# A change to a kernel

A Trainium2 kernel in Tile. Each change is traced through the code before it is run; then its result is given, and at the end why.

## The inputs

From the reference program:

~~~python
kernel_name = 'mk_adj_resnorm_d4_adj_256_c5a1b3'
~~~

The reference program's inputs, by name, type and shape:

~~~text
x: float32 [3327, 256]
adj: float32 [3327, 3327]
L0_gnn_W: float32 [256, 512]
L1_gnn_gcn_w: float32 [256, 256]
L1_gnn_gcn_b: float32 [256]
L1_gnn_ln_g: float32 [256]
L1_gnn_ln_b: float32 [256]
L1_gnn_w_in: float32 [256, 1024]
L1_gnn_conv_w: float32 [512, 4]
L1_gnn_conv_b: float32 [512]
L1_gnn_w_xp: float32 [512, 48]
L1_gnn_w_dt: float32 [16, 512]
L1_gnn_b_dt: float32 [512]
L1_gnn_A_log: float32 [512, 16]
L1_gnn_D_skip: float32 [512]
L1_gnn_w_out: float32 [512, 256]
L2_gnn_W: float32 [256, 256]
L2_gnn_attn_src: float32 [1, 256]
L2_gnn_attn_dst: float32 [1, 256]
L3_gnn_W1: float32 [64, 256]
L3_gnn_W2: float32 [64, 64]
L3_gnn_W3: float32 [64, 256]
L3_gnn_U1: float32 [2, 256, 256]
L3_gnn_U2: float32 [2, 256, 256]
L3_gnn_ln_g: float32 [256]
L3_gnn_ln_b: float32 [256]
~~~

## The kernel

This version passes the check below. Parts that the changes do not touch are left out, as marked.

~~~python
import math
from contextlib import ExitStack
import concourse.bass as bass
import concourse.tile as tile
from concourse import mybir
from concourse.masks import make_identity
from concourse._compat import with_exitstack
F32 = mybir.dt.float32
BF16 = mybir.dt.bfloat16
I32 = mybir.dt.int32
AF = mybir.ActivationFunctionType
ALU = mybir.AluOpType
AX = mybir.AxisListType
PSUM = bass.MemoryType.PSUM
DRAM = bass.MemoryType.DRAM
P = 128
D = 256
EPS = 1e-5
JH = 13
J0 = 4
JC = 9
WC = 512
DI = 512
NG = DI // P
DS = 16
DTR = 16
DA = 64
BIG = 40.0
TOP_P = 0.9
NEG = -1e30
SEG = 128
RP0, RPT = 6, 6
UNDER = 24.0
HUGE = 1e38
J3 = 5
DL = 3
KC = 416
@with_exitstack
def gnn_kernel(ctx: ExitStack, tc: tile.TileContext, n: int, a: dict, out: bass.AP):
    nc = tc.nc
    nt = -(-n // P)
    npad = nt * P
    consts = ctx.enter_context(tc.tile_pool(name="consts", bufs=1))
    keep = ctx.enter_context(tc.tile_pool(name="keep", bufs=1))
    small = ctx.enter_context(tc.tile_pool(name="small", bufs=4))
    ident = consts.tile([P, P], F32, name="ident")
    make_identity(nc, ident)
    eps_t = consts.tile([P, 1], F32, name="eps_t")
    nc.vector.memset(eps_t, EPS)
    rdeg = consts.tile([P, nt], F32, name="rdeg")
    X = keep.tile([P, nt, D], F32, name="X")
    F = keep.tile([P, nt, D + 1], F32, name="F")
    col = keep.tile([P, nt, 2], F32, name="col")
    def load(pool, name):
        t = pool.tile(list(a[name].shape), F32, name=name)
        nc.sync.dma_start(t, a[name])
        return t
    def load_row(pool, name):
        src = a[name]
        t = pool.tile([P, D], F32, name=name)
        nc.sync.dma_start(t, bass.AP(tensor=src.tensor, offset=src.offset, ap=[[0, P], [1, D]]))
        return t
    def rstd_of(dst, var):
        std = small.tile([P, var.shape[1]], F32, name="std")
        nc.scalar.activation(std, var, AF.Sqrt, bias=eps_t)
        nc.vector.reciprocal(dst, std)
    def stats(mv, y):
        st = small.tile([P, 6], F32, name="bnst")
        nc.vector.bn_stats(st, y)
        nc.vector.bn_aggr(mv, st)
    def standardize(dst, y, mean, rstd):
        nc.vector.tensor_scalar(dst, y, mean, rstd, op0=ALU.subtract, op1=ALU.mult)
    def layernorm(dst, y):
        mv = small.tile([P, 2], F32, name="mv")
        stats(mv, y)
        rs = small.tile([P, 1], F32, name="rs")
        rstd_of(rs, mv[:, 1:2])
        standardize(dst, y, mv[:, 0:1], rs)
    def transposed(pool, psum, src, name):
        pt = psum.tile([P, D // P, P], F32, name="ps")
        for k in range(D // P):
            nc.tensor.transpose(pt[:, k, :], src[:, k * P:(k + 1) * P], ident)
        t = pool.tile([P, D // P, P], F32, name=name)
        nc.scalar.copy(t, pt)
        return t
    def aggregate(atp, psum, it, rhs, cols, jh=JH, source=None):
        acc = psum.tile([P, cols], F32, name="acc")
        for j0 in range(0, nt, jh):
            m = min(jh, nt - j0)
            if source is not None:
                nc.sync.dma_start(rhs[:, j0:j0 + m, :D], source[:, j0:j0 + m, :])
            at = atp.tile([P, jh, P], F32, name="at")
            nc.sync.dma_start(at[:, :m, :], a["adjT"][it][:, j0:j0 + m, :])
            for j in range(m):
                nc.tensor.matmul(acc, at[:, j, :], rhs[:, j0 + j, :],
                                 start=(j0 + j == 0), stop=(j0 + j == nt - 1))
        return acc
    def attend(pool, psum, w, rhs):
        acc = psum.tile([P, D], F32, name="acc")
        for j0 in range(0, nt, 4):
            m = min(4, nt - j0)
            pt = psum.tile([P, 4, P], F32, name="ps")
            for j in range(m):
                nc.tensor.transpose(pt[:, j, :], w[:, (j0 + j) * P:(j0 + j + 1) * P], ident)
            wt = pool.tile([P, 4, P], F32, name="wt", bufs=3)
# ... lines 106 to 110 left out
    wkq = [keep.tile([P, 2, 2 * DA], F32, name=f"wkq{h}") for h in range(2)]
    def projections(wpool, psum):
# ... lines 113 to 116 left out
        for k in range(2):
            pt = psum.tile([DA, P], F32, name="ps")
            nc.tensor.transpose(pt, w1[:, k, :], ident)
            wt = wpool.tile([DA, P], F32, name=f"w1t{k}")
            nc.scalar.copy(wt, pt)
            pw = psum.tile([P, DA], F32, name="ps")
            nc.tensor.matmul(pw, wt, w2, start=True, stop=True)
            for h in range(2):
                nc.scalar.copy(wkq[h][:, k, (1 - h) * DA:(2 - h) * DA], pw)
    with tc.tile_pool(name="l1b", bufs=1) as wpool, tc.tile_pool(name="l1at", bufs=2) as l1at:
        X0 = F[:, :, :D]
        with tc.tile_pool(name="l0", bufs=1) as pool, tc.tile_pool(name="l0w", bufs=2) as work, \
                tc.tile_pool(name="l0at", bufs=4) as atp, \
                tc.tile_pool(name="l0p", bufs=2, space=PSUM) as psum:
            xa = pool.tile([P, nt, D + 1], F32, name="xa")
            nc.vector.memset(xa[:, :, D:], 1.0)
            for it in range(nt):
                if it:
                    acc = aggregate(atp, psum, it, xa, D + 1)
                else:
                    acc = aggregate(atp, psum, it, xa, D + 1, J0, a["x"])
                    w0 = load(pool, "w0")
                xt = work.tile([P, D // P, P], F32, name="xt")
                nc.sync.dma_start(xt, a["xT"][:, :, it * P:(it + 1) * P])
                deg = small.tile([P, 1], F32, name="deg")
                nc.vector.tensor_scalar_add(deg, acc[:, D:D + 1], 1.0)
                nc.vector.reciprocal(rdeg[:, it:it + 1], deg)
                m = work.tile([P, D], F32, name="m")
                nc.vector.tensor_scalar_mul(m, acc[:, :D], rdeg[:, it:it + 1])
                mt = transposed(work, psum, m, "mt")
                po = psum.tile([P, D], F32, name="po")
# ... lines 148 to 150 left out
                y = work.tile([P, D], F32, name="y")
# ... lines 152 to 155 left out
        with tc.tile_pool(name="l1aw", bufs=1) as cwork, tc.tile_pool(name="l1c", bufs=2) as ch, \
                tc.tile_pool(name="l1t", bufs=3) as tmp, tc.tile_pool(name="l1s", bufs=2) as work, \
                tc.tile_pool(name="l1y", bufs=1, space=PSUM) as ypsum, \
                tc.tile_pool(name="l1p", bufs=2, space=PSUM) as psum, \
                tc.tile_pool(name="l1q", bufs=1, space=PSUM) as cpsum:
            def scratch():
                return tmp.tile([P, NG, 3 + WC], F32, name="t")
            gw = load(wpool, "gcn_w")
            w_dt = wpool.tile([6 * DS + DTR, DI], F32, name="w_dt")
# ... lines 165 to 167 left out
            def by_channel(name):
                t = wpool.tile([P, D // P], F32, name=name)
                nc.sync.dma_start(t, bass.AP(tensor=a[name].tensor, offset=a[name].offset, ap=[[1, P], [P, D // P]]))
                return t
# ... lines 172 to 176 left out
            carry = wpool.tile([P, DS, NG], F32, name="carry")
            nc.vector.memset(carry, 0.0)
            last = wpool.tile([P, NG, 3], F32, name="last")
            nc.vector.memset(last, 0.0)
            BC = 2 * DS
            w_sp = wpool.tile([P, NG, 3 * BC + DTR], F32, name="w_sp")
            nc.sync.dma_start(w_dt[3 * BC:, :], a["w_dt"])
            three = wpool.tile([3 * BC, BC], BF16, name="three")
# ... lines 185 to 188 left out
            wg = wpool.tile([P, 2, D + 2], F32, name="wg")
# ... lines 190 to 197 left out
            mhalf = wpool.tile([P, 4], F32, name="mhalf")
            nc.vector.memset(mhalf, -0.5)
            ends = []
            while not ends or ends[-1] < npad:
                prev = ends[-1] if ends else 0
                ends.append(min(npad, prev + min(WC, (len(ends) + 1) * P)))
            nch = len(ends)
            starts = [0] + ends[:-1]
            hTs, us, szs, splits = {}, {}, {}, {}
            def power(rs, var):
                nc.gpsimd.tensor_scalar(rs, var, EPS, None, op0=ALU.add)
                nc.gpsimd.tensor_tensor(rs, rs, mhalf[:, :var.shape[1]], op=ALU.pow)
            def convolve():
                rest = []
                full = 0
                for it in range(nt):
                    cb = cpsum.tile([P, 2, D], F32, name="cb")
                    acc, tp = cb[:, 0, :], cb[:, 1, :]
                    for j in range(nt):
                        if j % JC == 0:
                            m = min(JC, nt - j)
                            at = l1at.tile([P, JC, P], F32, name="at")
# ... lines 220 to 225 left out
                    m = cwork.tile([P, D], F32, name="m")
# ... lines 227 to 233 left out
                    mt = cwork.tile([P, D], F32, name="m")
                    nc.scalar.copy(mt, tp)
                    for k in range(2):
                        nc.tensor.matmul(acc, mt[:, k * P:(k + 1) * P], gw[:, k, :], start=(k == 0), stop=False)
                    nc.tensor.matmul(acc, one, gb, start=False, stop=True)
                    h = cwork.tile([P, D], F32, name="hn")
                    nc.scalar.activation(h, acc, AF.Relu)
                    rs = small.tile([P, 1], F32, name="rs")
                    nb = small.tile([P, 1], F32, name="nb")
                    def measure(h=h, rs=rs, nb=nb):
                        mv = small.tile([P, 2], F32, name="mv")
                        stats(mv, h)
                        power(rs, mv[:, 1:2])
                        nc.gpsimd.tensor_scalar(nb, mv[:, 0:1], rs, -1.0, op0=ALU.mult, op1=ALU.mult)
                    def norm(h=h, rs=rs, nb=nb):
                        tc.keep_in_program_order(nc.scalar.activation(h, h, AF.Identity, scale=rs, bias=nb))
                    def turn(it=it, h=h):
                        c = next(x for x in range(nch) if it * P < ends[x])
                        i = it * P - starts[c]
                        if i == 0:
                            hTs[c] = ch.tile([P, D // P, WC], F32, name="hT")
                        pt = psum.tile([P, WC], F32, name="ps")
                        for k in range(2):
                            nc.tensor.transpose(pt[:, k * P:(k + 1) * P], h[:, k * P:(k + 1) * P], ident)
                        for k in range(2):
                            nc.scalar.activation(hTs[c][:, k, i:i + P], pt[:, k * P:(k + 1) * P], AF.Identity,
                                                 scale=g1[:, k:k + 1], bias=b1[:, k:k + 1])
# ... lines 261 to 272 left out
            def pump(steps=1, tiles=0):
                nonlocal done
                while steps > 0 or done < min(tiles, nt):
                    t = next(stream, None)
                    if t is None:
                        return values()
                    done, steps = t, steps - 1
            def values():
# ... lines 281 to 285 left out
                pt = psum.tile([P, WC], F32, name="ps")
                for k in range(2):
                    nc.tensor.transpose(pt[:, k * P:(k + 1) * P], X[:, it, k * P:(k + 1) * P], ident)
                xt = cwork.tile([P, D], F32, name="m")
                nc.scalar.copy(xt, pt[:, :D])
                po = psum.tile([P, WC], F32, name="ps")
# ... lines 292 to 297 left out
            def project(c, g, w):
                ps = psum.tile([P, WC], F32, name="ps")
                for k in range(2):
                    nc.tensor.matmul(ps[:, :w], w_in[:, k, g * P:(g + 1) * P], hTs[c][:, k, :w],
                                     start=(k == 0), stop=(k == 1))
                return ps[:, :w]
            def head(c):
                w = ends[c] - starts[c]
                xc = scratch()
                nc.gpsimd.tensor_copy(xc[:, :, :3], last)
                u = us[c] = ch.tile([P, NG, WC], F32, name="u", bufs=1)[:, :, :w]
                for g in range(NG + 1):
# ... lines 310 to 318 left out
                    if g < NG:
                        yield None
                nc.gpsimd.tensor_copy(last, xc[:, :, w:w + 3])
                yield None
                nc.scalar.activation(u, u, AF.Silu)
                ps = psum.tile([P, WC], F32, name="ps")
# ... lines 325 to 327 left out
                parts = splits[c] = ch.tile([3 * BC, WC], BF16, name="parts")[:, :w]
# ... lines 329 to 337 left out
                for g in range(NG):
                    ps = psum.tile([P, WC], F32, name="ps")
                    nc.tensor.matmul(ps[:, :w], w_dt[3 * BC:, g * P:(g + 1) * P], left[3 * BC:],
                                     start=True, stop=True)
                    nc.scalar.activation(v[:, g, :], ps[:, :w], AF.Identity, bias=b_dt[:, g:g + 1])
                    nc.scalar.activation(e[:, g, :], ps[:, :w], AF.Abs, bias=b_dt[:, g:g + 1])
# ... lines 344 to 354 left out
                dt = ch.tile([P, NG, WC], F32, name="dt", bufs=1)[:, :, :w]
                nc.vector.scalar_tensor_tensor(dt, v, 0.0, e1, op0=ALU.max, op1=ALU.add)
                du = ch.tile([P, NG, WC], F32, name="du", bufs=1)[:, :, :w]
# ... lines 358 to 361 left out
            def gate_input(c, g):
                w = us[c].shape[2]
                if g == 0:
                    szs[c] = ch.tile([P, NG, WC], F32, name="sz", bufs=1)[:, :, :w]
                nc.scalar.copy(szs[c][:, g, :], project(c, NG + g, w))
            dAs, dbs = ([cwork.tile([P, NG * (1 + WC)], F32, name=f"{x}{i}") for i in range(2)] for x in ("dA", "db"))
            def by_group(t, w):
                return t[:, :NG * (1 + w)].rearrange("p (g w) -> p g w", g=NG)
            def row(c, s):
                parts = splits[c]
                w = parts.shape[1]
                pb = psum.tile([P, WC], F32, name="ps")[:, :w]
                with tc.high_priority():
                    nc.tensor.matmul(pb, three[:, s:s + 1].to_broadcast([3 * BC, P]), parts, start=True, stop=True)
                B = work.tile([P, 1, WC], F32, name="row", bufs=2)[:, :, :w]
                with tc.high_priority():
                    nc.scalar.copy(B[:, 0, :], pb)
                return B
            def decay(x, s):
                c, dt, du = x
                w = dt.shape[2]
                dA, db = (by_group(x[s % 2], w) for x in (dAs, dbs))
                if s < 2 and (c == 0 or w != ends[c - 1] - starts[c - 1]):
                    nc.gpsimd.memset(dA[:, :, 0:1], 0.0)
                nc.gpsimd.tensor_copy(db[:, :, 0], carry[:, s, :])
                for g in range(NG):
                    nc.scalar.activation(dA[:, g, 1:], dt[:, g, :], AF.Exp, scale=A[:, g, s:s + 1])
            def feed(x, s, B):
                du = x[2]
                w = du.shape[2]
                nc.vector.tensor_mul(by_group(dbs[s % 2], w)[:, :, 1:], du, B.to_broadcast([P, NG, w]))
            def scan(x, s):
                w = x[2].shape[2]
                h = work.tile([P, NG * (1 + WC)], F32, name="h")
                m = NG * (1 + w)
                nc.vector.tensor_tensor_scan(h[:, :m], dAs[s % 2][:, :m], dbs[s % 2][:, :m],
                                             initial=0.0, op0=ALU.mult, op1=ALU.add)
                h = by_group(h, w)
                nc.gpsimd.tensor_copy(carry[:, s, :], h[:, :, w])
                return h[:, :, 1:]
            def reader(x, s):
                parts = splits[x[0]]
                w = parts.shape[1]
                C = cpsum.tile([P, 1, WC], F32, name="C")[:, :, :w]
                nc.tensor.matmul(C[:, 0, :], three[:, DS + s:DS + s + 1].to_broadcast([3 * BC, P]), parts,
                                 start=True, stop=True)
                return C
            def gate(c, ys):
                sz = szs[c]
                for g in range(NG):
                    nc.vector.tensor_mul(sz[:, g, :], ys[g][:, :sz.shape[2]], sz[:, g, :])
            def back(c):
                sz = szs[c]
                m = sz.shape[2] // P
                mv = small.tile([P, WC // P, 2], F32, name="mvc")
                for i in range(m):
                    it = starts[c] // P + i
                    po = psum.tile([P, WC], F32, name="ps")[:, :D]
# ... lines 420 to 422 left out
                    nc.vector.tensor_add(X[:, it, :], X0[:, it, :], po)
                    stats(mv[:, i, :], X[:, it, :])
                rs = small.tile([P, WC // P], F32, name="rsc")
                power(rs[:, :m], mv[:, :m, 1])
                nb = small.tile([P, WC // P], F32, name="nbc")
                nc.gpsimd.tensor_tensor(nb[:, :m], mv[:, :m, 0], rs[:, :m], op=ALU.mult)
                nc.gpsimd.tensor_scalar(nb[:, :m], nb[:, :m], -1.0, None, op0=ALU.mult)
                yield
                for i in range(m):
                    it = starts[c] // P + i
                    x = nc.scalar.activation(X[:, it, :], X[:, it, :], AF.Identity, scale=rs[:, i:i + 1], bias=nb[:, i:i + 1])
                    if i == 0:
                        tc.keep_in_program_order(x)
# ... lines 436 to 447 left out
            C = reader(x, 0)
            ys = ahead = None
            for c in range(nch):
                w = us[c].shape[2]
                for s in range(DS):
# ... lines 453 to 467 left out
                    if nxt:
                        C = reader(*nxt)
                    if s == 0:
                        ys = [ypsum.tile([P, WC], F32, name=f"y{g}") for g in range(NG)]
                        for g in range(NG):
                            nc.tensor.matmul(ys[g][:, :w], ident, us[c][:, g, :], start=True, stop=False)
                    for g in range(NG):
                        nc.tensor.matmul(ys[g][:, :w], ident, h[:, g, :], start=False, stop=(s == DS - 1))
                    if s == 0 and c:
                        tail = back(c - 1)
                    if s in (0, 4) and c:
                        next(tail)
                    if 2 <= s < 2 + NG:
                        gate_input(c, s - 2)
                    if s == 8:
                        nc.scalar.activation(szs[c], szs[c], AF.Silu)
                    if c or s % 4 < 3:
                        pump()
                    if DS - 13 <= s < DS - 1 and c + 1 < nch:
                        if s == DS - 13:
                            pump(steps=0, tiles=ends[c + 1] // P)
                            ahead = head(c + 1)
                        y = next(ahead)
                if c + 1 < nch:
                    x = y
# ... lines 493 to 495 left out
            while valued < nt:
                values()
    half = nt // 2 * P
    nseg = npad // SEG
    with tc.tile_pool(name="l3", bufs=1) as pool, tc.tile_pool(name="l3d", bufs=1, space=DRAM) as dram:
        kT = [pool.tile([2 * DA, half], F32, name=f"kT{p}") for p in range(2)]
        qd = [dram.tile([nt, 2 * DA, P], F32, name=f"qd{p}") for p in range(2)]
        mhalf = pool.tile([P, 1], F32, name="mhalf")
        nc.vector.memset(mhalf, -0.5)
        def power(rs, mv):
            nc.gpsimd.tensor_scalar(rs, mv[:, 1:2], EPS, None, op0=ALU.add)
            nc.gpsimd.tensor_tensor(rs, rs, mhalf, op=ALU.pow)
        def key_and_query(work, ps, p, it, xt):
            h, j = divmod(it * P, half)
            for k in range(2):
                nc.tensor.matmul(ps, wkq[h][:, k, :], xt[:, k, :], start=(k == 0), stop=(k == 1))
            key, query = (slice(x * DA, (x + 1) * DA) for x in (h, 1 - h))
            nc.scalar.copy(kT[p][key, j:j + P], ps[key, :])
            q = work.tile([2 * DA, P], F32, name="q")
            nc.scalar.copy(q[query, :], ps[query, :])
            for x in (0, DA):
                nc.sync.dma_start(qd[p][it, x:x + DA, :], q[query, :])
        def layer2_any():
            with tc.tile_pool(name="l2", bufs=1) as pool, tc.tile_pool(name="l2w", bufs=2) as work, \
                    tc.tile_pool(name="l2p", bufs=3, space=PSUM) as psum:
                wg = load(pool, "gat_w")
                asr, ads = (load_row(pool, x) for x in ("attn_src", "attn_dst"))
                H = F[:, :, :D]
                src = pool.tile([P, npad], F32, name="src")
                mv_all = pool.tile([P, nt, 2], F32, name="mv_all")
                rs_all = pool.tile([P, nt], F32, name="rs_all")
                for it in range(nt):
                    xt = transposed(work, psum, X[:, it, :], "xt")
                    po = psum.tile([P, D], F32, name="acc")
# ... lines 530 to 532 left out
                    for k, v in enumerate((asr, ads)):
                        scr = work.tile([P, D], F32, name="scr")
                        nc.vector.scalar_tensor_tensor(scr, H[:, it, :], 1.0, v, op0=ALU.mult, op1=ALU.mult,
                                                       accum_out=col[:, it, k:k + 1])
                for j0 in range(0, nt, 4):
                    m = min(4, nt - j0)
                    pt = psum.tile([P, 4, P], F32, name="ps")
# ... lines 540 to 542 left out
                for it in range(nt):
                    ad = work.tile([P, n], F32, name="ad", bufs=1)
                    nc.sync.dma_start(ad, a["adj"][it * P:(it + 1) * P, :])
                    s = work.tile([P, npad], F32, name="s")
                    if npad > n:
                        nc.vector.memset(s[:, n:], 0.0)
                    sn = s[:, :n]
# ... lines 550 to 552 left out
                    neg = small.tile([P, 1], F32, name="neg")
# ... lines 554 to 556 left out
                    den = small.tile([P, 1], F32, name="den")
# ... lines 558 to 561 left out
                    o = work.tile([P, D], F32, name="o")
                    nc.vector.tensor_scalar_mul(o, acc, den)
                    ex = work.tile([P, D], F32, name="ex")
# ... lines 565 to 572 left out
                for it in range(nt):
                    xt = transposed(work, psum, X[:, it, :], "xt")
                    key_and_query(work, psum.tile([P, P], F32, name="ps"), 0, it, xt)
        with tc.tile_pool(name="l2c", bufs=1) as cpool:
            fit = cpool.tile([1, 1], I32, name="fit")
            with tc.tile_pool(name="l2a", bufs=1) as wpool, \
                    tc.tile_pool(name="l2p", bufs=3, space=PSUM) as psum:
                big = wpool.tile([P, nt, 2], F32, name="big")
                nc.scalar.activation(big, col, AF.Abs)
                m = wpool.tile([P, 2], F32, name="m")
                nc.vector.reduce_max(m, big.rearrange("p t k -> p k t"), axis=AX.X)
                pm = psum.tile([2, P], F32, name="ps")
                nc.tensor.transpose(pm, m, ident)
                m2 = wpool.tile([2, 1], F32, name="m2")
                nc.vector.reduce_max(m2, pm, axis=AX.X)
                one = wpool.tile([2, 1], F32, name="one")
                nc.vector.memset(one, 1.0)
                ps = psum.tile([1, 1], F32, name="ps")
                nc.tensor.matmul(ps, m2, one, start=True, stop=True)
                f = wpool.tile([1, 1], F32, name="f")
                nc.vector.tensor_scalar(f, ps, BIG, None, op0=ALU.is_le)
                nc.vector.tensor_copy(fit, f)
                q = cpool.tile([P, nt], F32, name="q")
                nc.scalar.activation(q, col[:, :, 0], AF.Exp, scale=0.8)
                eps = cpool.tile([P, nt], F32, name="eps")
                nc.scalar.activation(eps, col[:, :, 1], AF.Exp, scale=-1.0)
                nc.vector.tensor_scalar_mul(eps, eps, 1e-8)
                r = cpool.tile([P, npad], F32, name="r")
                for j0 in range(0, nt, 4):
                    m = min(4, nt - j0)
                    pt = psum.tile([P, 4, P], F32, name="ps")
# ... lines 604 to 607 left out
            def layer2():
                with tc.tile_pool(name="l2", bufs=1) as pool, tc.tile_pool(name="l2w", bufs=2) as work, \
                        tc.tile_pool(name="l2at", bufs=5) as atp, \
                        tc.tile_pool(name="l2p", bufs=3, space=PSUM) as psum:
                    def project(it):
                        xt = transposed(work, psum, X[:, it, :], "xt")
                        key_and_query(work, psum.tile([P, P], F32, name="ps"), 0, it, xt)
                    for it in range(nt):
                        acc = psum.tile([P, D + 1], F32, name="acc")
                        for j0 in range(0, nt, JH):
                            m = min(JH, nt - j0)
                            at = atp.tile([P, JH, P], F32, name="at")
                            nc.sync.dma_start(at[:, :m, :], a["adjT"][it][:, j0:j0 + m, :])
                            w = work.tile([P, JH, P], F32, name="w", bufs=1)
# ... lines 622 to 631 left out
                        den = small.tile([P, 1], F32, name="den")
                        nc.vector.tensor_add(den, acc[:, D:], eps[:, it:it + 1])
                        nc.vector.reciprocal(den, den)
                        ex = work.tile([P, D], F32, name="ex")
                        nc.vector.tensor_scalar(ex, acc[:, :D], den, 0.0, op0=ALU.mult, op1=ALU.min)
                        nc.scalar.activation(ex, ex, AF.Exp)
                        o = work.tile([P, D], F32, name="o")
# ... lines 639 to 641 left out
                        mv = small.tile([P, 2], F32, name="mv")
                        stats(mv, o)
                        rs = small.tile([P, 1], F32, name="rs")
                        power(rs, mv)
                        nc.gpsimd.tensor_scalar(X[:, it, :], o, mv[:, 0:1], rs, op0=ALU.subtract, op1=ALU.mult)
                    project(nt - 1)
            with tc.If(nc.values_load(fit[0:1, 0:1]) > 0) as small_scores:
# ... lines 649 to 651 left out
        sd = dram.tile([nt, P, D], F32, name="sd")
        u1, u2 = (load(pool, x) for x in ("U1", "U2"))
        g3, b3 = (load_row(pool, x) for x in ("ln3_g", "ln3_b"))
        ones = pool.tile([P, 8 * max(RP0, RPT)], F32, name="ones")
        nc.vector.memset(ones, 1.0)
        count = pool.tile([P, 8], F32, name="count")
        for k in range(8):
            nc.vector.memset(count[:, k:k + 1], k)
        valid = pool.tile([P, 1], F32, name="valid")
        if npad > n:
            nc.vector.reduce_sum(valid, ident[:, P - (npad - n):], axis=AX.X)
            nc.vector.tensor_scalar(valid, valid, -1.0, 1.0, op0=ALU.mult, op1=ALU.add)
        else:
            nc.vector.memset(valid, 1.0)
        Y = F[:, :, :D]
        G = pool.tile([P, nt, D], F32, name="G")
        tots, vs, kepts = ([pool.tile([P, nt], F32, name=f"{x}{p}") for p in range(2)] for x in ("tot", "v", "kept"))
        def in_order(op):
            return lambda *x, **k: tc.keep_in_program_order(op(*x, **k))
        def scores(work, psum, p, q, e):
            copy = in_order(nc.scalar.copy) if p else nc.scalar.copy
            if npad > n:
                nc.gpsimd.memset(e[:, n:], NEG)
            halves = e.rearrange("p (h c) -> p h c", h=2)
            for c0 in range(0, half, KC):
                pl = psum.tile([P, 2, 512], F32, name="sc", bufs=1)
                ws = [min(KC, n - c0 - h * half) for h in range(2)]
                with tc.high_priority():
                    for h, w in enumerate(ws):
                        k = slice(h * DA, (h + 1) * DA)
                        nc.tensor.matmul(pl[:, h, :w], q[k, :], kT[p][k, c0:c0 + w], start=True, stop=True)
                if ws[0] == ws[1]:
                    copy(halves[:, :, c0:c0 + ws[0]], pl[:, :, :ws[0]])
# ... lines 685 to 688 left out
        def aggregated(atp, psum, it, rhs, each=J3):
            acc = psum.tile([P, D], F32, name="acc")
            for j0 in range(0, nt, J3):
                m = min(J3, nt - j0)
                at = atp.tile([P, J3, P], F32, name="at")
                nc.sync.dma_start(at[:, :m, :], a["adjT"][it][:, j0:j0 + m, :])
                for j in range(m):
                    nc.tensor.matmul(acc, at[:, j, :], rhs[:, j0 + j, :],
                                     start=(j0 + j == 0), stop=(j0 + j == nt - 1))
                    if (j0 + j) % each == each - 1 or j0 + j == nt - 1:
                        yield None
            yield acc
        def diffused(work, atp, psum, p, it, out, each=J3):
            rd = rdeg[:, it:it + 1]
            t = work.tile([P, D], F32, name="t")
            nc.gpsimd.tensor_scalar(t, (Y if p else X)[:, it, :], rd, None, op0=ALU.mult)
            if p:
                s = work.tile([P, D], F32, name="s")
                nc.sync.dma_start(s, sd[it])
                nc.gpsimd.tensor_tensor(t, t, s, op=ALU.add)
            for acc in aggregated(atp, psum, it, Y if p else X, each):
                if acc is None:
                    yield
            d = work.tile([P, D], F32, name="xf", bufs=DL + 2)
            nc.vector.scalar_tensor_tensor(d, acc, rd, t, op0=ALU.mult, op1=ALU.add)
            out.append(d)
        def attended(work, psum, e, rhs, tp=2, copy=nc.scalar.copy):
            acc = psum.tile([P, D], F32, name="acc")
            for j0 in range(0, nt, 4):
                m = min(4, nt - j0)
                pt = psum.tile([P, 4, P], F32, name="tp", bufs=tp)
                for j in range(m):
                    nc.tensor.transpose(pt[:, j, :], e[:, (j0 + j) * P:(j0 + j + 1) * P], ident)
                wt = work.tile([P, 4, P], F32, name="wt", bufs=3)
# ... lines 723 to 728 left out
        def last_of(steps):
            *_, x = steps
            return x
        def segment_tops(cand, z, m=nseg):
            for s in range(m):
                nc.vector.max(cand[:, s * 8:(s + 1) * 8], z[:, s * SEG:(s + 1) * SEG])
        def candidates(work):
            return work.tile([P, nseg * 8], F32, name="cand")
        def ranked(work, cand, rounds):
            top = work.tile([P, 8 * rounds], F32, name="top")
            rest = work.tile([P, nseg * 8], F32, name="rest", bufs=1)
            for r in range(rounds):
                left = rest if r else cand
                nc.vector.max(top[:, r * 8:(r + 1) * 8], left)
                if r + 1 < rounds:
                    nc.vector.match_replace(rest, top[:, r * 8:(r + 1) * 8], left, NEG)
            return top
        def crossing(work, v, top, base, lim):
            k = top.shape[1]
            cs = work.tile([P, k], F32, name="cs", bufs=1)
            nc.vector.tensor_tensor_scan(cs, ones[:, :k], top, initial=base, op0=ALU.mult, op1=ALU.add)
            over = work.tile([P, k], F32, name="over", bufs=1)
            nc.vector.scalar_tensor_tensor(over, cs, lim, top, op0=ALU.is_ge, op1=ALU.mult)
            nc.vector.reduce_max(v, over, axis=AX.X)
            return cs
        def t1(sm, name, w=1):
            return sm.tile([P, w], F32, name=name)
        def limit(sm, total):
            lim = t1(sm, "lim")
            nc.vector.tensor_scalar_mul(lim, total, TOP_P)
            return lim
        def search_short(work, sm, e, total, v, kept):
            cand = candidates(work)
            segment_tops(cand, e)
            top = ranked(work, cand, RP0)
            neg = t1(sm, "neg")
            nc.vector.tensor_scalar_mul(neg, top[:, 0:1], -1.0)
            nc.scalar.activation(e, e, AF.Exp, bias=neg, accum_out=total)
            nc.scalar.activation(top, top, AF.Exp, bias=neg)
            crossing(work, v, top, 0.0, limit(sm, total))
            nc.vector.scalar_tensor_tensor(e, e, v, e, op0=ALU.is_ge, op1=ALU.mult, accum_out=kept)
            yield
        here = tc.keep_in_program_order
        bound = [None]
        def search_long(work, sm, e, total, v, kept, halves=False):
            def t(name):
                return t1(sm, name)
            m8, neg, hneg, root = t1(sm, "m8", 8), t("neg"), t("hneg"), t("root")
            nc.vector.max(m8, e[:, :KC])
            nc.vector.tensor_scalar_mul(hneg, m8[:, 0:1], -0.5)
            nc.vector.tensor_scalar_mul(neg, m8[:, 0:1], -1.0)
            junk = work.tile([P, npad], BF16, name="junk", bufs=1)
            yield
            here(nc.scalar.activation(junk, e, AF.Exp, bias=hneg, scale=0.5, accum_out=root))
            yield
            here(nc.scalar.activation(e, e, AF.Exp, bias=neg, accum_out=total))
            yield
            lim = limit(sm, total)
            c1 = t("c1")
            nc.vector.reciprocal(c1, root)
            nc.vector.tensor_mul(c1, c1, total)
            nc.vector.scalar_tensor_tensor(c1, c1, 0.301, c1, op0=ALU.mult, op1=ALU.mult)
            nc1, f1, sg, k1, m1 = t("nc1"), t("fs1"), t("sg"), t("k1"), t("m1")
            nc.vector.tensor_scalar_mul(nc1, c1, -1.0)
            yield
            here(nc.scalar.activation(junk, e, AF.Relu, bias=nc1, accum_out=f1))
            yield
            here(nc.scalar.activation(junk, e, AF.Sign, bias=c1, scale=-1.0, accum_out=sg))
            yield
            nc.vector.tensor_scalar(k1, sg, -0.5, npad / 2, op0=ALU.mult, op1=ALU.add)
            nc.vector.scalar_tensor_tensor(m1, k1, c1, f1, op0=ALU.mult, op1=ALU.add)
            rc, na = t("rc"), t("na")
            nc.vector.reciprocal(rc, c1)
            nc.vector.tensor_scalar(na, m1, lim, rc, op0=ALU.subtract, op1=ALU.mult)
            den, nu, p, q = t("den"), t("nu"), t("p"), t("q")
            nc.vector.tensor_scalar(den, k1, 0.5, UNDER, op0=ALU.mult, op1=ALU.add)
# ... lines 805 to 822 left out
            yield
            here(nc.scalar.activation(junk, e, AF.Relu, bias=nc2, accum_out=f2))
            yield
            here(nc.scalar.activation(junk, e, AF.Sign, bias=c2, scale=-1.0, accum_out=sg))
            yield
            nc.vector.tensor_scalar(k2, sg, -0.5, npad / 2, op0=ALU.mult, op1=ALU.add)
            nc.vector.scalar_tensor_tensor(m2, k2, c2, f2, op0=ALU.mult, op1=ALU.add)
            nc.vector.tensor_sub(dm, m1, m2)
# ... lines 831 to 839 left out
            for h, r in enumerate((rest, base)):
                part = e[:, h * half:(h + 1) * half]
                z = work.tile([P, half], F32, name="z", bufs=1)
# ... lines 843 to 876 left out
        def normalizer(sm, kept, total):
            f = t1(sm, "f")
            nc.vector.scalar_tensor_tensor(f, total, 1e-12, kept, op0=ALU.mult, op1=ALU.max)
            nc.vector.reciprocal(f, f)
            return f
        def first(work, psum, it, acc, f, xf):
            xa = work.tile([P, D], F32, name="h")
            nc.scalar.mul(xa, acc, f)
            yield
            pt = psum.tile([P, 4, P], F32, name="pj")
# ... lines 887 to 889 left out
            xt = work.tile([P, 4, P], F32, name="xt", bufs=1)
            nc.vector.tensor_copy(xt, pt)
            yield
            ps = psum.tile([P, 2, D], F32, name="pj")
            pg = psum.tile([P, 2, D], F32, name="pj")
# ... lines 895 to 903 left out
            s = work.tile([P, D], F32, name="s")
            nc.vector.tensor_add(s, ps[:, 0, :], X[:, it, :])
            nc.sync.dma_start(sd[it], s)
            nc.scalar.copy(Y[:, it, :], ps[:, 1, :])
            nc.scalar.copy(G[:, it, :], pg[:, 0, :])
            key_and_query(work, pg[:, 1, :P], 1, it, xt[:, 2:, :])
            yield
        def second(work, psum, it, acc, f, xf):
            h = work.tile([P, D], F32, name="h")
            nc.vector.scalar_tensor_tensor(h, acc, f, xf, op0=ALU.mult, op1=ALU.add)
            xb = work.tile([P, D], F32, name="t")
            nc.gpsimd.tensor_tensor(xb, X[:, it, :], b3, op=ALU.add)
            mv = small.tile([P, 2], F32, name="mv")
            stats(mv, h)
            rs = small.tile([P, 1], F32, name="rs")
            power(rs, mv)
            yield
            nc.vector.scalar_tensor_tensor(h, h, mv[:, 0:1], g3, op0=ALU.subtract, op1=ALU.mult)
            nc.vector.scalar_tensor_tensor(h, h, rs, xb, op0=ALU.mult, op1=ALU.add)
            mv = small.tile([P, 2], F32, name="mv")
            stats(mv, h)
            rs = small.tile([P, 1], F32, name="rs")
            power(rs, mv)
            yield
            nb = small.tile([P, 1], F32, name="nb")
            nc.vector.scalar_tensor_tensor(nb, mv[:, 0:1], -1.0, rs, op0=ALU.mult, op1=ALU.mult)
            here(nc.scalar.activation(h, h, AF.Identity, scale=rs, bias=nb))
            m = min(P, n - it * P)
            nc.sync.dma_start(out[it * P:it * P + m, :], h[:m, :])
            yield
        def unresolved(sm, psum, p):
            tol = 4e-6
            tot, v, kept = tots[p], vs[p], kepts[p]
            a, f1, f2 = (sm.tile([P, nt], F32, name=x, bufs=1) for x in ("fa", "f1", "f2"))
            nc.vector.scalar_tensor_tensor(a, tot, -TOP_P, kept, op0=ALU.mult, op1=ALU.add)
            nc.vector.scalar_tensor_tensor(f1, tot, tol, a, op0=ALU.mult, op1=ALU.add)
            nc.vector.tensor_scalar(f1, f1, 0.0, None, op0=ALU.is_ge)
            nc.vector.tensor_sub(a, a, v)
            nc.vector.scalar_tensor_tensor(f2, tot, -tol, a, op0=ALU.mult, op1=ALU.add)
            nc.vector.scalar_tensor_tensor(f1, f2, 0.0, f1, op0=ALU.is_lt, op1=ALU.mult)
            nc.vector.tensor_scalar(f1, f1, -1.0, 1.0, op0=ALU.mult, op1=ALU.add)
            nc.vector.tensor_mul(f1[:, nt - 1:], f1[:, nt - 1:], valid)
            pf = psum.tile([1, nt], F32, name="acc")
            nc.tensor.matmul(pf, ones[:, 0:1], f1, start=True, stop=True)
            fl = pool.tile([1, nt + 1], F32, name=f"fl{p}")
            nc.vector.tensor_copy(fl[:, :nt], pf)
            nc.vector.reduce_sum(fl[:, nt:], pf, axis=AX.X)
            return fl
        def both(*parts):
            parts = list(parts)
            while parts:
                parts = [x for x in parts if next(x, parts) is not parts]
        with tc.tile_pool(name="l3w", bufs=2) as work, tc.tile_pool(name="l3s", bufs=4) as sm, \
                tc.tile_pool(name="l3at", bufs=3) as atp:
            def start(p, t, es, searches, search):
                q = work.tile([2 * DA, P], F32, name="q")
                nc.sync.dma_start(q, qd[p][t])
                es[t] = work.tile([P, npad], F32, name="e", bufs=4)
                searches[t] = search(work, sm, es[t], *(x[p][:, t:t + 1] for x in (tots, vs, kepts)),
                                     **({"halves": True} if p and t == nt - 1 else {}))
                return scores(work, psum, p, q, es[t])
            with tc.tile_pool(name="l3p", bufs=2, space=PSUM) as psum:
                es, searches, xfs, todo = {}, {}, [], None
                for i in range(-1, nt):
                    parts = []
                    if i + 1 < nt:
                        parts.append(start(0, i + 1, es, searches, search_short))
                    more = range(len(xfs), min(nt, i + DL + 1))
                    for j in more[:1]:
                        parts.append(diffused(work, atp, psum, 0, j, xfs))
                    both(*parts)
                    if todo is not None:
                        next(todo)
                    if i + 1 < nt:
                        next(searches[i + 1])
                    for j in more[1:]:
                        both(diffused(work, atp, psum, 0, j, xfs))
                    if i >= 0:
                        f = normalizer(sm, kepts[0][:, i:i + 1], tots[0][:, i:i + 1])
                        values = attended(work, psum, es[i], X)
                        next(values)
                        if todo is not None:
                            next(todo)
                        todo = first(work, psum, i, last_of(values), f, xfs[i])
                        next(todo)
                both(todo)
                fl0 = unresolved(sm, psum, 0)
            with tc.tile_pool(name="l3q", bufs=3, space=PSUM) as psum:
                es, searches, xfs = {}, {}, []
                result = iter(())
                for i in range(-2, nt + 1):
                    def search(t):
                        if 0 <= t < nt:
                            next(searches[t])
                    values, logits, spread = iter(()), iter(()), iter(())
                    if 0 < i:
                        values = attended(work, psum, es[i - 1], G, 3, in_order(nc.scalar.copy))
                    if i + 2 < nt:
                        logits = start(1, i + 2, es, searches, search_long)
                    more = range(len(xfs), min(nt, max(i, 0) + DL + 1))
                    if more:
                        spread = diffused(work, atp, psum, 1, more[0], xfs, 5)
                    search(i)
                    next(spread, None)
                    next(values, None)
                    search(i + 1)
                    next(result, None)
                    search(i)
                    search(i)
                    next(spread, None)
                    next(values, None)
                    search(i + 1)
                    next(result, None)
                    search(i + 1)
                    search(i)
                    next(spread, None)
                    next(values, None)
                    search(i + 1)
                    next(spread, None)
                    next(values, None)
                    search(i + 1)
                    for _ in result:
                        pass
                    search(i)
                    next(logits, None)
                    next(spread, None)
                    next(values, None)
                    next(logits, None)
                    search(i + 1)
                    search(i)
                    next(values, None)
                    search(i + 1)
                    next(logits, None)
                    both(spread)
                    next(values, None)
                    search(i + 1)
                    both(logits)
                    search(i)
                    search(i + 2)
                    if 0 < i:
                        f = normalizer(sm, kepts[1][:, i - 1:i], tots[1][:, i - 1:i])
                        result = second(work, psum, i - 1, next(values), f, xfs[i - 1])
                    for j in more[1:]:
                        both(diffused(work, atp, psum, 1, j, xfs))
                both(result)
                fl = unresolved(sm, psum, 1)
            fi0 = pool.tile([1, nt + 1], I32, name="fi0")
            fi1 = pool.tile([1, nt + 1], I32, name="fi1")
            nc.vector.tensor_copy(fi0, fl0)
            nc.vector.tensor_scalar_add(fl, fl, fl0[:, nt:])
            nc.vector.tensor_copy(fi1, fl)
        def top_p(work, sm, pw, e, total):
            lim = limit(sm, total)
            junk = work.tile([P, n], BF16, name="junk", bufs=1)
            c, d, mass = (t1(sm, x) for x in ("c", "d", "mass"))
            nc.vector.memset(c, 2.0 ** -7)
            def over():
                nc.vector.scalar_tensor_tensor(junk, e, c, e, op0=ALU.is_ge, op1=ALU.mult, accum_out=mass)
            for step in (8, 4, 2, 1):
                over()
                hi, lo = (2.0 ** (step // 2), 2.0 ** -(step // 2)) if step > 1 else (1.0, 0.5)
                nc.vector.tensor_scalar(d, mass, lim, hi - lo, op0=ALU.is_ge, op1=ALU.mult)
                nc.vector.scalar_tensor_tensor(c, d, lo, c, op0=ALU.add, op1=ALU.mult)
# ... lines 1067 to 1069 left out
            for k in range(23):
                over()
                nc.vector.tensor_scalar(d, mass, lim, 0.5 if k < 22 else 1.0, op0=ALU.is_ge, op1=ALU.subtract)
                nc.vector.scalar_tensor_tensor(c, d, bits[:, k:k + 1], c, op0=ALU.mult, op1=ALU.add)
            nc.vector.scalar_tensor_tensor(junk, e, c, e, op0=ALU.is_gt, op1=ALU.mult, accum_out=mass)
            ties = t1(sm, "ties")
            nc.vector.reciprocal(ties, c)
            nc.vector.tensor_sub(d, lim, mass)
            nc.vector.tensor_scalar(ties, ties, d, 1.0, op0=ALU.mult, op1=ALU.add)
            nc.vector.tensor_scalar(junk, e, c, None, op0=ALU.is_equal)
            r = work.tile([P, n], F32, name="rank", bufs=1)
            nc.vector.tensor_tensor_scan(r, junk, junk, initial=0.0, op0=ALU.add, op1=ALU.max)
            nc.vector.scalar_tensor_tensor(r, r, ties, junk, op0=ALU.is_lt, op1=ALU.mult)
            nc.vector.scalar_tensor_tensor(r, e, c, r, op0=ALU.is_gt, op1=ALU.max)
            kept = t1(sm, "kept")
            nc.vector.scalar_tensor_tensor(e, e, 1.0, r, op0=ALU.mult, op1=ALU.mult, accum_out=kept)
            return kept
        def again(p, it):
            with tc.tile_pool(name="l3w", bufs=2) as work, tc.tile_pool(name="l3s", bufs=1) as sm, \
                    tc.tile_pool(name="l3at", bufs=2) as atp, tc.tile_pool(name="l3p", bufs=2, space=PSUM) as psum:
# ... lines 1090 to 1092 left out
                q = work.tile([2 * DA, P], F32, name="q")
                nc.sync.dma_start(q, qd[p][it])
                e = work.tile([P, npad], F32, name="e", bufs=1)
                both(scores(work, psum, p, q, e))
                m8, neg, total = t1(sm, "m8", 8), t1(sm, "neg"), t1(sm, "total")
                nc.vector.max(m8, e)
                nc.vector.tensor_scalar(neg, m8[:, 0:1], -1.0, math.log(1.5), op0=ALU.mult, op1=ALU.add)
                nc.scalar.activation(e, e, AF.Exp, bias=neg, accum_out=total)
                f = normalizer(sm, top_p(work, sm, pw, e[:, :n], total), total)
                xfs = []
                both(diffused(work, atp, psum, p, it, xfs))
                acc = last_of(attended(work, psum, e, G if p else X))
                both((second if p else first)(work, psum, it, acc, f, xfs[0]))
        bad = nc.values_load(fi1[0:1, nt:nt + 1])
        with tc.If(bad > 0):
# ... lines 1108 to 1112 left out
def kernel(**inputs):
# ... lines 1114 to 1118 left out
    nt = -(-n // P)
    npad = nt * P
    def rows(w):
        return w.reshape(w.shape[0] // P, P, *w.shape[1:]).swapaxes(0, 1)
    x = np.pad(i["x"], ((0, npad - n), (0, 0)))
    adj = np.pad(i["adj"], ((0, npad - n), (0, npad - n)))
    u = {k: np.stack([rows(m.T) for m in i[f"L3_gnn_{k}"]], 1) for k in ("U1", "U2")}
    arrays = {
# ... lines 1127 to 1155 left out
    arrays = {k: np.ascontiguousarray(v) for k, v in arrays.items()}
    nc = bacc.Bacc("TRN2", target_bir_lowering=False, num_devices=1)
    aps = {
        k: nc.dram_tensor(f"in_{k}", v.shape, mybir.dt.from_np(v.dtype), kind="ExternalInput").ap()
        for k, v in arrays.items()
    }
    out = nc.dram_tensor("out", (n, D), F32, kind="ExternalOutput").ap()
# ... lines 1163 to 1167 left out
~~~

## The check

Each version is built for the chip and then run in the instruction-level simulator with its race detector on. The run must end, and the outputs must be finite and agree with the reference within bounds. A version can fail by a data race, a semaphore race, a deadlock, NaN or inf, wrong values, a read of memory that it has not written, or a refusal by the build. The simulator fills memory that was never written with NaN and refuses most reads of bytes that still belong to an earlier tile. Tile gives a tile its slot at its first write; tiles of one tag take their slots in the order in which the code first writes them, while other ready work may be reordered; a deadlock over slots is found when the kernel is built.

## Change 1, to the kernel above

~~~diff
--- before.py
+++ after.py
@@ -769,6 +769,7 @@
             nc.vector.scalar_tensor_tensor(e, e, v, e, op0=ALU.is_ge, op1=ALU.mult, accum_out=kept)
             yield
         here = tc.keep_in_program_order
+        junks = [None]
         bound = [None]
         def search_long(work, sm, e, total, v, kept, halves=False):
             def t(name):
@@ -777,7 +778,7 @@
             nc.vector.max(m8, e[:, :KC])
             nc.vector.tensor_scalar_mul(hneg, m8[:, 0:1], -0.5)
             nc.vector.tensor_scalar_mul(neg, m8[:, 0:1], -1.0)
-            junk = work.tile([P, npad], BF16, name="junk", bufs=1)
+            junk = junks[0] = junks[0] or work.tile([P, npad], BF16, name="junk", bufs=1)
             yield
             here(nc.scalar.activation(junk, e, AF.Exp, bias=hneg, scale=0.5, accum_out=root))
             yield
@@ -926,7 +927,7 @@
             power(rs, mv)
             yield
             nb = small.tile([P, 1], F32, name="nb")
-            nc.vector.scalar_tensor_tensor(nb, mv[:, 0:1], -1.0, rs, op0=ALU.mult, op1=ALU.mult)
+            nc.gpsimd.tensor_scalar(nb, mv[:, 0:1], rs, -1.0, op0=ALU.mult, op1=ALU.mult)
             here(nc.scalar.activation(h, h, AF.Identity, scale=rs, bias=nb))
             m = min(P, n - it * P)
             nc.sync.dma_start(out[it * P:it * P + m, :], h[:m, :])
@@ -1002,44 +1003,40 @@
                         logits = start(1, i + 2, es, searches, search_long)
                     more = range(len(xfs), min(nt, max(i, 0) + DL + 1))
                     if more:
-                        spread = diffused(work, atp, psum, 1, more[0], xfs, 5)
+                        spread = diffused(work, atp, psum, 1, more[0], xfs, 1)
+                    def slot(products, looks, pair=False):
+                        if pair:
+                            next(logits, None)
+                        for _ in range(products):
+                            next(spread, None)
+                        next(values, None)
+                        search(looks)
                     search(i)
-                    next(spread, None)
-                    next(values, None)
-                    search(i + 1)
+                    slot(3, i + 1, True)
                     next(result, None)
                     search(i)
-                    search(i)
-                    next(spread, None)
-                    next(values, None)
-                    search(i + 1)
-                    next(result, None)
                     search(i + 1)
                     search(i)
-                    next(spread, None)
+                    next(logits, None)
+                    next(result, None)
+                    search(i + 2)
+                    for _ in range(3):
+                        next(spread, None)
                     next(values, None)
-                    search(i + 1)
-                    next(spread, None)
-                    next(values, None)
-                    search(i + 1)
+                    search(i)
                     for _ in result:
                         pass
+                    slot(3, i + 1, True)
+                    slot(3, i + 1, True)
+                    both(logits)
                     search(i)
-                    next(logits, None)
-                    next(spread, None)
-                    next(values, None)
-                    next(logits, None)
+                    slot(5, i + 2)
                     search(i + 1)
                     search(i)
-                    next(values, None)
-                    search(i + 1)
-                    next(logits, None)
+                    slot(5, i + 1)
+                    slot(4, i + 1)
                     both(spread)
-                    next(values, None)
-                    search(i + 1)
-                    both(logits)
                     search(i)
-                    search(i + 2)
                     if 0 < i:
                         f = normalizer(sm, kepts[1][:, i - 1:i], tots[1][:, i - 1:i])
                         result = second(work, psum, i - 1, next(values), f, xfs[i - 1])
~~~

### Trace

1. Hunks in the diff's order.
- `junks = [None]` adds a Python list.
- `junk = junks[0] = junks[0] or work.tile(...)` turns one BF16 `[P, npad]` tile per search (tag `junk`, one slot) into one tile for all searches.
- `nb` in `second` moves from VectorE to GpSimd.
- `diffused(..., xfs, 1)` makes the generator yield after every matmul instead of every fifth.
- The loop body gains `slot`, and the order of `search`, `logits`, `spread`, `values` and `result` steps changes. It touches `e` (4 slots), PSUM `sc` (1), `acc` (3), `tp` (3), and the tags of `sm` and `work`.

2. Sizes. `scores` steps `range(0, half, KC)` without capping a chunk at `half`, so `half` must be a multiple of 416. With `half = nt // 2 * 128`, nt = 26 gives 1664 = 4 × 416, which agrees with JH = 13. The next steps use nt = 26 and four logits chunks.

3. Count of search steps. Each `next(searches[t])` has no default, so too many calls would raise and too few would leave work out.
- Old: t gets 1 call as i+2, 8 as i+1, 7 as i, in all 16.
- New, as i+2: the bare `search(i + 2)` and `slot(5, i + 2)`, 2 calls.
- New, as i+1: `slot(3)`, bare, `slot(3)`, `slot(3)`, bare, `slot(5)`, `slot(4)`, 7 calls.
- New, as i: top, after the bare i+1 pair begins (one before it, one after), after `next(values)`, after `both(logits)`, after the bare i+1, and the last, 7 calls.
The sum is 16 again. The guard `if 0 <= t < nt` covers i = -2 (only search 0), i = 24 (no i+2) and i = 26.

4. Is `e` written before search i+2 reads it? Its first step reads `e[:, :KC]` through `nc.vector.max(m8, e[:, :KC])`. Before it come the `next(logits, None)` in `slot(3, i + 1, True)` and a bare `next(logits, None)`. Chunk c0 = 0 writes `halves[:, :, 0:416]`, so columns 0 to 415 and `half` to `half`+415. Lines 685 to 688 hold the uneven copy and the yield and are not printed. The loop suspends per chunk, and two resumptions reach past chunk 0 if the yield follows the copy. The second step, `activation(junk, e, AF.Exp, ...)`, reads all of `e`, and sits in `slot(5, i + 2)`, after `both(logits)`. The in-place `activation(e, e, ...)` comes later still, in the next trip. Closed.

5. Slots of `e`. In trip i, `values` reads es[i-1], search i holds es[i], search i+1 es[i+1], and logits write es[i+2]: four tiles for `bufs=4`. The tile that gives up its slot is es[i-2], whose transposes ended when trip i-1 called `next(values)` for its acc. The write now comes earlier in the trip, yet still after that. No cycle.

6. The shared `junk`. With the old one-slot tag, the new order would put search i+2's first junk write (its step 2) before search i+1's step 8 and 9 writes, so a fresh tile would wait on a release that lies behind it in the ScalarE program order. The list removes that: only one tile ever takes the slot. What does a search read back from it? The printed uses are all outputs of `nc.scalar.activation(junk, ...)` whose result is `accum_out`; none is an input. Parts of `search_long` are left out, so a reader there cannot be excluded, but no printed line has one. The writes are on ScalarE, whose queue the Trainium skill gives as strict FIFO, and the framework tracks write-after-write on the tile. `junks[0] or` evaluates None the first time, then a tile object. `again` uses its own `junk` in `top_p`, and does not touch the list. Good.

7. The small tiles of `sm` (4 slots). Up to three searches are open: i in steps 10 to 16, i+1 in 3 to 9, i+2 in 1 and 2. Tiles such as `m8`, `neg`, `hneg`, `root` are first written at steps 1 and 2 and read by step 4; `c1`, `k1`, `m1` begin at step 4 or later. At most three tiles of a tag are live if a search takes each name once, which the printed lines show. `z`, `rest`, `cs` belong to the tail of search i alone, since i+1 stops at step 9, as before. `bound` is used only in unseen lines.

8. Count of `spread`. `each=1` gives 26 yields. The nexts are 3+3+3+3+5+5+4 = 26; `both(spread)` then resumes once, receives acc and writes `d`. Does the yield test emit `None` twice at the last j? The condition is one `or`, so once. At i = -2, `more` is 0..3; j = 0 goes through `spread`, the rest through `more[1:]`. At i = -1 and 0 it is empty, and `next(spread, None)` on an empty iterator is harmless. At i = 1, j = 4.

9. Count of `values`. Seven groups of four (26/4): nexts in six slots plus one bare make 7, then `next(values)` in the call of `second` is the eighth, as in the old body, which also had 7 and 1. `result` gets two nexts and then the `for`, unchanged.

10. PSUM `acc`, three slots. First writes go spread, values, spread, values. In trip i+1, s(i+1) and v(i+1) are opened while v(i) awaits `next(result)`. v(i+1) takes s(i)'s slot, finished in `both(spread)` of trip i; s(i+2) takes v(i)'s, read in trip i+1. Banks: sc 2, acc 3, tp 3, eight in all, unchanged. `sc` has one slot, each chunk copied before the next is emitted.

11. Tags `t`, `xf`. `t` of `diffused` is first written in the first slot, then `xb` in `next(result)`, the same order, two slots, both finished in the trip. `xf` has five: the read of xfs[i-2] in `next(result)` precedes the new `d` in `both(spread)`. The old order held there too.

12. `nc.gpsimd.tensor_scalar(nb, mv[:, 0:1], rs, -1.0, op0=mult, op1=mult)` computes mean × rstd × -1, equal to the old line. All operands are SBUF `[P, 1]`, so GpSimd's lack of PSUM access does not matter. `measure` uses the same form. `rs` comes from GpSimd itself through `power`, with a tracked dependency.

13. Names. `slot` closes over `logits`, `spread`, `values`, which are rebound before each use in the trip. The layer 1 function `values` is no longer called by then.

14. Weighing. All counts match, no tag needs a slot held by later code, and the arithmetic is the same. The riskiest new access is the max over `e[:, :KC]` after two logits resumptions, closed by chunk 0 covering exactly KC columns. The remaining doubt is unseen use of `junk` or `bound` in `search_long`. The forecast is a pass.

Verdict before the run: it passes the check (chance of passing: 86 in 100).

### Result

The version passed the check.

## Why change 1 passed

A near version deadlocked:

~~~text
DeadlockException: Deadlock detected!
Tile e_19223 (needed by I-19239, InstMemset from kernel.py::674) is waiting for a slot of tag 'e' (without tag= or offset=, a tile's tag is its name) of pool 'l3w' (bufs=4); all of that tag's slots are held by e_18478, e_18692, e_18774, e_18937.
Tile q_19221 (needed by I-19222, InstDMACopy from kernel.py::960) is waiting for a slot of tag 'q' (without tag= or offset=, a tile's tag is its name) of pool 'l3w' (bufs=2); all of that tag's slots are held by q_18772, q_18935.
[cut]
~~~

From that version to this one:

~~~diff
--- before.py
+++ after.py
@@ -770,4 +770,5 @@
             yield
         here = tc.keep_in_program_order
+        junks = [None]
         bound = [None]
         def search_long(work, sm, e, total, v, kept, halves=False):
@@ -778,5 +779,5 @@
             nc.vector.tensor_scalar_mul(hneg, m8[:, 0:1], -0.5)
             nc.vector.tensor_scalar_mul(neg, m8[:, 0:1], -1.0)
-            junk = work.tile([P, npad], BF16, name="junk", bufs=1)
+            junk = junks[0] = junks[0] or work.tile([P, npad], BF16, name="junk", bufs=1)
             yield
             here(nc.scalar.activation(junk, e, AF.Exp, bias=hneg, scale=0.5, accum_out=root))
~~~

The easiest place to break is the new `slot(5, i + 2)`. It runs the second step of search i+2, the first write of its `junk`, when search i+1 has taken only six steps (two in the previous trip, four in this one). The `Relu` with `nc2` and the `Sign` with `c2` of search i+1, its steps 8 and 9 at the earliest, come later in the code. With one `junk` tile per search and `bufs=1`, the new tile waits for the old one's release, which waits for those later activations. `here(...)` keeps them behind the waiting `Exp`, so the cycle closes.

`junk = junks[0] = junks[0] or work.tile(...)` removes it: one tile is written throughout, and no printed line reads it.

The near version differs only in these lines and deadlocked. Its message names `e` (all four slots held) and `q` (both held); the cut text may hold `junk`. Likely the stalled searches kept their `e` tiles, so the `InstMemset` of the next `e` could not start. The slot rule comes from the checker's description and the message. In the old order, search i had finished ten steps before search i+1 first wrote `junk`.

On a chip. No chip run of this version is shown, and a pass in the simulator leaves that open.

The trace in hindsight. The forecast was right, and step 6 decided it: it predicts the near version's stall. Recounted: search calls 2 + 7 + 7 = 16 (before: 1 + 8 + 7); products 3+3+3+3+5+5+4 = 26; `values` 7 + 1; PSUM banks 2 + 3 + 3 = 8.

Step 14 ranked the early `max` over `e[:, :KC]` as riskiest; the near run shows the `junk` slot was the place that breaks. Steps 4, 6, 7 and 9 rest partly on left-out lines: the yield in `scores`, other uses of `junk`, single use of names in `search_long`, and the yields of `attended`. Step 2 infers 26 tiles. The pass settles, for the simulator, the doubts about an unseen `junk` reader and the early `max`.

To carry over. When a reordering of interleaved generators starts a later search before an earlier one ends, check each one-slot tag: the later tile's first write must not stand, on an engine held in program order, before the earlier tile's last use. For a scratch output that nobody reads, one shared tile avoids the slot wait.
